# Reassociating the aggregation as (A·X)·W, equal main and mid groups of nine slots, and a last slot whose final loads are contracted directly into rows

A Trainium2 kernel in raw Bass, reviewed for correctness before it was run.

## The reference

~~~python
import numpy as np
import jax
import jax.numpy as jnp
def _softmax(x, axis=-1):
    return jax.nn.softmax(x, axis=axis)
def _gelu(x):
    return jax.nn.gelu(x, approximate=True)
def _silu(x):
    return jax.nn.silu(x)
def _sigmoid(x):
    return jax.nn.sigmoid(x)
def _layernorm(x, axis=-1, eps=1e-05):
    m = jnp.mean(x, axis=axis, keepdims=True)
    v = jnp.var(x, axis=axis, keepdims=True)
    return (x - m) / jnp.sqrt(v + eps)
def _scatter_add(tgt, idx, src, axis=0):
    return tgt.at[idx].add(src)
def _segment_sum(src, seg, n):
    return jax.ops.segment_sum(src, seg, n)
kernel_name = 'mk_adj_resnorm_d1_adj_r2_59a106'
def setup_inputs(seed: int=0):
    np.random.seed(seed)
    _w = jnp.asarray
    def _rec_inputs():
        import jax
        import jax.numpy as jnp
        _gk = jax.random.key(seed)
        x = -0.000929 + 1 * jax.random.normal(jax.random.fold_in(_gk, 1), (8192, 64), jnp.float32)
        _a = jax.random.bernoulli(jax.random.fold_in(_gk, 2), 0.000488281, (8192, 8192))
        _a = jnp.logical_or(_a, jnp.swapaxes(_a, -1, -2))
        _a = jnp.logical_or(_a, jnp.eye(8192, dtype=bool))
        _af = _a.astype(jnp.float32)
        _af = _af * jax.random.uniform(jax.random.fold_in(_gk, 3), (8192, 8192), jnp.float32, 0.05, 6.10351e-05)
        adj = _af
        return (x, adj)
    x, adj = _rec_inputs()
    def _L0_gnn_setup():
        import jax, jax.numpy as jnp
        import numpy as np
        N, D = (8192, 64)
        key = jax.random.key(seed)
        k1, k2, k3, k4 = jax.random.split(key, 4)
        X = jax.random.normal(k1, (N, D), dtype=jnp.float32)
        A_hat = jax.random.uniform(k2, (N, N), dtype=jnp.float32) / N
        w = jax.random.uniform(k3, (N,), dtype=jnp.float32)
        W_agg = jax.random.normal(k4, (D, D), dtype=jnp.float32) * (1.0 / np.sqrt(D))
        return {'X': X, 'A_hat': A_hat, 'w': w, 'W_agg': W_agg}
    _L0_gnn_all = _L0_gnn_setup()
    _L0_gnn_in = {k: v for k, v in _L0_gnn_all.items() if k in ('w', 'W_agg')}
    del _L0_gnn_all
    return {'x': x, 'adj': adj, 'L0_gnn_w': _L0_gnn_in['w'], 'L0_gnn_W_agg': _L0_gnn_in['W_agg']}
def reference(x, adj, L0_gnn_w, L0_gnn_W_agg):
    import jax
    import jax.numpy as jnp
    def _L0_gnn_ref(X, A_hat, w, W_agg):
        import jax, jax.numpy as jnp
        import numpy as np
        N, D = (8192, 64)
        agg = A_hat @ (X @ W_agg)
        aggregated_term = w[:, None] * jax.nn.relu(agg)
        residual_term = (1.0 - w)[:, None] * X
        return aggregated_term + residual_term
    x = _layernorm(x + _L0_gnn_ref(x, adj, L0_gnn_w, L0_gnn_W_agg), axis=-1)
    return x
_drawn_inputs = setup_inputs
def setup_inputs(seed=0):
    import zlib
    import numpy as np
    out = dict(_drawn_inputs(seed))
    spreads = {}
    factors = {}
    for name, (base, spread) in spreads.items():
        noise = np.random.default_rng([zlib.crc32(name.encode()), seed]).standard_normal(out[name].shape)
        drawn = base * np.exp(spread * noise) if base else spread * noise
        out[name] = jnp.asarray(drawn.astype(out[name].dtype))
    for name, factor in factors.items():
        out[name] = (out[name] * factor).astype(out[name].dtype)
    return out
~~~

## The kernel before

This version passed the check below.

~~~python
import concourse.bass as bass
from concourse import mybir
from contextlib import ExitStack
P = 128
D = 64
EPS = 1e-5
HALVES = 1
MAIN_SLOTS = 10
MID_SLOTS = 3
LAST_SLOTS = 1
SUB = 8
RING = 4
MID_LOADS = (8, 8, 8, 8, 8, 8, 8, 5, 3)
LAST_LOADS = (16, 13, 10, 7, 5, 4, 3, 2, 2, 2)
PB = 4
def gnn_residual_layernorm(nc, x, adj_main, adj_mid, adj_last, w, w_agg, out):
    fp32 = mybir.dt.float32
    ALU = mybir.AluOpType
    ACT = mybir.ActivationFunctionType
    AX = mybir.AxisListType
    T = x.shape[0] // P
    G, C = adj_main.shape[:2]
    MID, LAST = G, G + 1
    MID_T0 = G * MAIN_SLOTS
    LAST_T0 = MID_T0 + MID_SLOTS
    COLS = MAIN_SLOTS * P
    HALF = MAIN_SLOTS // 2
    BANKS = 2
    CHUNK = HALF * P // BANKS
    MID_BANKS = -(-MID_SLOTS * P // 512)
    MID_CHUNK = MID_SLOTS * P // MID_BANKS
    BLOCKS = T // 2 // PB
    MID_LOAD0 = G * C
    LAST_LOAD0 = MID_LOAD0 + len(MID_LOADS)
    assert C * SUB == T == sum(MID_LOADS) == sum(LAST_LOADS) and LAST_T0 + LAST_SLOTS == T and C % RING == 0
    DVE_PRE = 2
    DVE_GROUP, VAR_STEP = 7, 6
    LAST_STEP0 = DVE_PRE + LAST * DVE_GROUP
    LAST_VAR_STEP = 4
    def arrivals(load):
        return 16 * (load // RING + 1)
    ctx = ExitStack()
    with ctx:
        def sb(name, shape):
            return ctx.enter_context(nc.sbuf_tensor(name, shape, fp32))
        def psum(name, shape):
            return ctx.enter_context(nc.psum_tensor(name, shape, fp32))
        def sem(name):
            return ctx.enter_context(nc.semaphore(name))
        ring = sb("ring", [P, RING, SUB * COLS])
        xres = sb("xres", [P, T, D])
        xw = sb("xw", [P, T, D])
        xT = sb("xT", [P, 2, PB * P])
        w_sb = sb("w_sb", [P, T])
        two_minus_w = sb("two_minus_w", [P, T])
        wagg2 = sb("wagg2", [P, D])
        ident = sb("ident", [P, P])
        ident2 = sb("ident2", [P, D])
        eps = sb("eps", [P, 1])
        aggT = sb("aggT", [P, HALF * P])
        y = sb("y", [P, MAIN_SLOTS, D])
        sq = sb("sq", [P, MAIN_SLOTS, D])
        rowsum = sb("rowsum", [P, MAIN_SLOTS])
        varsum = sb("varsum", [P, MAIN_SLOTS])
        std = sb("std", [P, MAIN_SLOTS])
        rstd = sb("rstd", [P, MAIN_SLOTS])
        stats = sb("stats", [P, 6])
        mv = sb("mv", [P, 2])
        bank = psum("bank", [P, 8, 512])
        xT_ps = bank[:, 0:2]
        xw_ps = [[bank[:, 2 + 2 * i + h, 0:PB * D].rearrange("p (n d) -> p n d", d=D) for h in range(2)] for i in range(2)]
        acc = bank[:, 2:4]
        mid_acc = bank[:, 4:6]
        last_acc = bank[:, 0]
        rows_ps = bank[:, 6:8].rearrange("p b n -> p (b n)")
        loaded = [sem(f"loaded{r}") for r in range(RING)]
        last_loaded = [sem(f"last_loaded{k}") for k in range(len(LAST_LOADS))]
        slot_free = sem("slot_free")
        x_in, w_in, wagg_in = sem("x_in"), sem("w_in"), sem("wagg_in")
        ident_zero, ident_ready, ident2_ready = sem("ident_zero"), sem("ident_ready"), sem("ident2_ready")
        eps_ready = sem("eps_ready")
        xT_done, xT_copied = sem("xT_done"), sem("xT_copied")
        xw_done, xw_copied = sem("xw_done"), sem("xw_copied")
        last_done = sem("last_done")
        agg_copied = sem("agg_copied")
        rows_done = sem("rows_done")
        dve_step = sem("dve_step")
        std_ready = sem("std_ready")
        out_ready = sem("out_ready")
        stored = sem("stored")
        block = ctx.enter_context(nc.Block())
        @block.sync
        def _(sp):
            sp.dma_start(xres[:], x.rearrange("(p t) d -> p t d", p=P)).then_inc(x_in, 16)
            for c in range(C):
                if c >= RING:
                    sp.wait_ge(slot_free, c - RING + 1)
                sp.dma_start(ring[:, c % RING], adj_main[0, c].rearrange("q s n -> q (s n)")).then_inc(loaded[c % RING], 16)
            with sp.Fori(1, G) as g:
                for c in range(C):
                    sp.wait_ge(slot_free, g * C + (c - RING + 1))
                    sp.dma_start(ring[:, c % RING],
                                 adj_main[bass.ds(g, 1), c].rearrange("o q s n -> (o q) (s n)")).then_inc(loaded[c % RING], 16)
            j = 0
            for i, n in enumerate(MID_LOADS):
                load = MID_LOAD0 + i
                sp.wait_ge(slot_free, load - RING + 1)
                sp.dma_start(ring[:, load % RING, 0:n * MID_SLOTS * P],
                             adj_mid[j // SUB, :, j % SUB:j % SUB + n].rearrange("q s n -> q (s n)")
                             ).then_inc(loaded[load % RING], 16)
                j += n
            sp.wait_ge(slot_free, LAST_LOAD0 - RING + 1)
            j = 0
            for k, n in enumerate(LAST_LOADS):
                sp.dma_start(ring[:, LAST_LOAD0 % RING, j * P:(j + n) * P],
                             adj_last[:, j:j + n].rearrange("q s n -> q (s n)")).then_inc(last_loaded[k], 16)
                j += n
        @block.gpsimd
        def _(pool):
            nc.gpsimd.memset(ident[:], 0.0).then_inc(ident_zero, 1)
            pool.wait_ge(ident_zero, 1)
            nc.gpsimd.affine_select(out=ident[:], in_=ident[:], compare_op=ALU.not_equal, fill=1.0, base=0,
                                    pattern=[[-1, P]], channel_multiplier=1).then_inc(ident_ready, 1)
            nc.gpsimd.memset(eps[:], EPS).then_inc(eps_ready, 1)
        @block.tensor
        def _(pe):
            def transpose_x(b):
                if b >= 2:
                    pe.wait_ge(xT_copied, b - 1)
                for i in range(PB):
                    t = 2 * (b * PB + i)
                    last = nc.tensor.transpose(xT_ps[:, b % 2, i * P:(i + 1) * P],
                                               xres[:, t:t + 2].rearrange("p t d -> p (t d)"), ident[:])
                last.then_inc(xT_done, 1)
            pe.wait_ge(ident_ready, 1)
            pe.wait_ge(x_in, 16)
            transpose_x(0)
            pe.wait_ge(wagg_in, 32)
            for b in range(BLOCKS):
                if b + 1 < BLOCKS:
                    transpose_x(b + 1)
                pe.wait_ge(xT_copied, b + 1)
                if b >= 2:
                    pe.wait_ge(xw_copied, b - 1)
                for i in range(PB):
                    for h in range(2):
                        last = nc.tensor.matmul(xw_ps[b % 2][h][:, i], xT[h * D:(h + 1) * D, b % 2, i * P:(i + 1) * P],
                                                wagg2[h * D:(h + 1) * D, :], start=True, stop=True)
                last.then_inc(xw_done, 1)
            pe.wait_ge(xw_copied, BLOCKS)
            def contract(slot, j0):
                for s in range(SUB):
                    j = j0 + s
                    for b in range(BANKS):
                        for h in range(2):
                            at = s * COLS + (h * BANKS + b) * CHUNK
                            last = nc.tensor.matmul(acc[h * D:(h + 1) * D, b, 0:CHUNK], xw[:, j], ring[:, slot, at:at + CHUNK],
                                                    start=j == 0, stop=j == T - 1)
                last.then_inc(slot_free, 1)
            def turn_back(g):
                pe.wait_ge(agg_copied, g + 1)
                pe.wait_ge(dve_step, g * DVE_GROUP + DVE_PRE)
                for k in range(HALF):
                    last = nc.tensor.transpose(rows_ps[:, k * P:(k + 1) * P], aggT[:, k * P:(k + 1) * P], ident[:])
                last.then_inc(rows_done, 1)
            with pe.Fori(0, G) as g:
                for c in range(C):
                    pe.wait_ge(loaded[c % RING], g * (16 * C // RING) + arrivals(c))
                    contract(c % RING, c * SUB)
                turn_back(g)
            j = 0
            for i, n in enumerate(MID_LOADS):
                load = MID_LOAD0 + i
                pe.wait_ge(loaded[load % RING], arrivals(load))
                for s in range(n):
                    h = (j + s) % 2
                    for b in range(MID_BANKS):
                        at = s * MID_SLOTS * P + b * MID_CHUNK
                        last = nc.tensor.matmul(mid_acc[h * D:(h + 1) * D, b, 0:MID_CHUNK], xw[:, j + s],
                                                ring[:, load % RING, at:at + MID_CHUNK], start=j + s < 2, stop=j + s >= T - 2)
                last.then_inc(slot_free, 1)
                j += n
            j = 0
            for k, n in enumerate(LAST_LOADS):
                pe.wait_ge(last_loaded[k], 16)
                for s in range(n):
                    h = (j + s) % 2
                    last = nc.tensor.matmul(last_acc[h * D:(h + 1) * D, 0:P], xw[:, j + s],
                                            ring[:, LAST_LOAD0 % RING, (j + s) * P:(j + s + 1) * P],
                                            start=j + s < 2, stop=j + s >= T - 2)
                j += n
                if k == 0:
                    pe.wait_ge(ident2_ready, 1)
                    pe.wait_ge(agg_copied, MID + 1)
                    pe.wait_ge(dve_step, MID * DVE_GROUP + DVE_PRE)
                    for i in range(MID_SLOTS):
                        turned = nc.tensor.matmul(rows_ps[:, i * D:(i + 1) * D], aggT[:, i * P:(i + 1) * P], ident2[:],
                                                  start=True, stop=True)
                    turned.then_inc(rows_done, 1)
            last.then_inc(last_done, 1)
            pe.wait_ge(agg_copied, LAST + 1)
            pe.wait_ge(dve_step, MID * DVE_GROUP + DVE_PRE + 1)
            nc.tensor.matmul(rows_ps[:, 0:D], aggT[:, 0:P], ident2[:], start=True, stop=True).then_inc(rows_done, 1)
        @block.scalar
        def _(act):
            for h in range(2):
                act.dma_start(wagg2[h * D:(h + 1) * D, :], w_agg).then_inc(wagg_in, 16)
            act.dma_start(w_sb[:], w.rearrange("(p t) -> p t", p=P)).then_inc(w_in, 16)
            nc.scalar.preload_act_table_set("sqrt_and_others")
            for b in range(BLOCKS):
                act.wait_ge(xT_done, b + 1)
                if b >= 2:
                    act.wait_ge(xw_done, b - 1)
                nc.scalar.copy(xT[:, b % 2], xT_ps[:, b % 2]).then_inc(xT_copied, 1)
            act.wait_ge(eps_ready, 1)
            out_rows = out.rearrange("(p t) d -> p t d", p=P)
            def finish(g, t0, n_slots, var, scale, var_step):
                act.wait_ge(dve_step, var_step)
                nc.scalar.activation(std[:, 0:n_slots], var, ACT.Sqrt, bias=eps[:, 0:1], scale=scale).then_inc(std_ready, 1)
                act.wait_ge(out_ready, g + 1)
                act.dma_start(out_rows[:, bass.ds(t0, n_slots)], xres[:, bass.ds(t0, n_slots)]).then_inc(stored, 16)
            with act.Fori(0, G) as g:
                act.wait_ge(slot_free, g * C + C)
                nc.scalar.activation(aggT[:].rearrange("p (b n) -> p b n", b=BANKS), acc[:, :, 0:CHUNK],
                                     ACT.Relu).then_inc(agg_copied, 1)
                finish(g, g * MAIN_SLOTS, MAIN_SLOTS, varsum[:], 1.0 / D, g * DVE_GROUP + (DVE_PRE + VAR_STEP))
            act.wait_ge(slot_free, LAST_LOAD0)
            nc.scalar.copy(aggT[:, 0:MID_SLOTS * P].rearrange("p (b n) -> p b n", b=MID_BANKS),
                           mid_acc[:, 0:MID_BANKS, 0:MID_CHUNK]).then_inc(agg_copied, 1)
            finish(MID, MID_T0, MID_SLOTS, varsum[:, 0:MID_SLOTS], 1.0 / D, MID * DVE_GROUP + DVE_PRE + VAR_STEP)
            act.wait_ge(last_done, 1)
            nc.scalar.copy(aggT[:, 0:P], last_acc[:, 0:P]).then_inc(agg_copied, 1)
            finish(LAST, LAST_T0, 1, mv[:, 1:2], 1.0, LAST_STEP0 + LAST_VAR_STEP)
            act.wait_ge(stored, 16 * (LAST + 1))
        @block.vector
        def _(dve):
            def step(instruction, count):
                instruction.then_inc(dve_step, 1)
                dve.wait_ge(dve_step, count)
            def over_row(v):
                return v.rearrange("p (n o) -> p n o", o=1).to_broadcast([P, v.shape[1], D])
            dve.wait_ge(ident_ready, 1)
            nc.vector.tensor_tensor(ident2[:], ident[:, 0:D], ident[:, D:P], ALU.add).then_inc(ident2_ready, 1)
            dve.wait_ge(w_in, 16)
            step(nc.vector.tensor_scalar(two_minus_w[:], w_sb[:], -1.0, 2.0, ALU.mult, ALU.add), 1)
            for b in range(BLOCKS):
                dve.wait_ge(xw_done, b + 1)
                for h in range(2):
                    last = nc.vector.tensor_copy(xw[:, 2 * PB * b + h:2 * PB * (b + 1):2], xw_ps[b % 2][h])
                last.then_inc(xw_copied, 1)
            dve.wait_ge(xT_done, BLOCKS)
            step(nc.vector.tensor_tensor(xres[:], xres[:], over_row(two_minus_w[:]), ALU.mult), DVE_PRE)
            def normalise(g, t0, n, base):
                v, s, residual = y[:, 0:n], sq[:, 0:n], xres[:, bass.ds(t0, n)]
                step(nc.vector.tensor_tensor(v, v, residual, ALU.add), base + 2)
                step(nc.vector.tensor_reduce(rowsum[:, 0:n], v, AX.X, ALU.add), base + 3)
                step(nc.vector.scalar_tensor_tensor(out=v, in0=over_row(rowsum[:, 0:n]), scalar=-1.0 / D, in1=v,
                                                    op0=ALU.mult, op1=ALU.add), base + 4)
                step(nc.vector.tensor_tensor(s, v, v, ALU.mult), base + 5)
                step(nc.vector.tensor_reduce(varsum[:, 0:n], s, AX.X, ALU.add), base + VAR_STEP)
                dve.wait_ge(std_ready, g + 1)
                step(nc.vector.reciprocal(rstd[:, 0:n], std[:, 0:n]), base + DVE_GROUP)
                nc.vector.tensor_tensor(residual, v, over_row(rstd[:, 0:n]), ALU.mult).then_inc(out_ready, 1)
            with dve.Fori(0, G) as g:
                base = g * DVE_GROUP + DVE_PRE
                dve.wait_ge(rows_done, g + 1)
                for h in range(2):
                    slots = bass.ds(g * MAIN_SLOTS + h * HALF, HALF)
                    last = nc.vector.tensor_tensor(
                        y[:, h * HALF:(h + 1) * HALF],
                        rows_ps[:, 0:MAIN_SLOTS * D].rearrange("p (k h d) -> p h k d", h=2, d=D)[:, h],
                        over_row(w_sb[:, slots]), ALU.mult)
                step(last, base + 1)
                normalise(g, g * MAIN_SLOTS, MAIN_SLOTS, base)
            base = MID * DVE_GROUP + DVE_PRE
            dve.wait_ge(rows_done, MID + 1)
            step(nc.vector.scalar_tensor_tensor(out=y[:, 0:MID_SLOTS],
                                                in0=rows_ps[:, 0:MID_SLOTS * D].rearrange("p (n d) -> p n d", d=D),
                                                scalar=0.0, in1=over_row(w_sb[:, MID_T0:LAST_T0]),
                                                op0=ALU.max, op1=ALU.mult), base + 1)
            normalise(MID, MID_T0, MID_SLOTS, base)
            v, t = y[:, 0], LAST_T0
            dve.wait_ge(rows_done, LAST + 1)
            step(nc.vector.tensor_scalar(v, rows_ps[:, 0:D], 0.0, w_sb[:, t:t + 1], ALU.max, ALU.mult), LAST_STEP0 + 1)
            step(nc.vector.tensor_tensor(v, v, xres[:, t], ALU.add), LAST_STEP0 + 2)
            step(nc.vector.bn_stats(stats[:], v), LAST_STEP0 + 3)
            step(nc.vector.bn_aggr(mv[:], stats[:]), LAST_STEP0 + LAST_VAR_STEP)
            dve.wait_ge(std_ready, LAST + 1)
            step(nc.vector.reciprocal(rstd[:, 0:1], std[:, 0:1]), LAST_STEP0 + 5)
            nc.vector.tensor_scalar(xres[:, t], v, mv[:, 0:1], rstd[:, 0:1], ALU.subtract, ALU.mult).then_inc(out_ready, 1)
def kernel(x, adj, L0_gnn_w, L0_gnn_W_agg):
    import numpy as np
    import concourse.bacc as bacc
    from concourse.bass_utils import run_bass_kernel_spmd
    n = x.shape[0]
    t = n // P
    c = t // SUB
    g = (t - MID_SLOTS - LAST_SLOTS) // MAIN_SLOTS
    mid_t0 = g * MAIN_SLOTS
    last_t0 = mid_t0 + MID_SLOTS
    a = np.asarray(adj).reshape(P, t, P, t)
    main = a[:, :mid_t0].reshape(P, g, MAIN_SLOTS // HALVES, HALVES, P, c, SUB).transpose(1, 5, 4, 6, 3, 2, 0)
    mid = a[:, mid_t0:last_t0].reshape(P, MID_SLOTS // HALVES, HALVES, P, c, SUB).transpose(4, 3, 5, 2, 1, 0)
    last = a[:, last_t0:].reshape(P, LAST_SLOTS // HALVES, HALVES, P, t).transpose(3, 4, 2, 1, 0)
    arrays = {
        "x_dram": np.ascontiguousarray(x),
        "adj_main_dram": np.ascontiguousarray(main).reshape(g, c, P, SUB, MAIN_SLOTS * P),
        "adj_mid_dram": np.ascontiguousarray(mid).reshape(c, P, SUB, MID_SLOTS * P),
        "adj_last_dram": np.ascontiguousarray(last).reshape(P, t, LAST_SLOTS * P),
        "w_dram": np.ascontiguousarray(L0_gnn_w),
        "w_agg_dram": np.ascontiguousarray(L0_gnn_W_agg),
    }
    nc = bacc.Bacc("TRN2", target_bir_lowering=False, num_devices=1)
    args = [nc.dram_tensor(name, v.shape, mybir.dt.from_np(v.dtype), kind="ExternalInput").ap() for name, v in arrays.items()]
    out = nc.dram_tensor("out_dram", x.shape, mybir.dt.float32, kind="ExternalOutput").ap()
    gnn_residual_layernorm(nc, *args, out)
    r = run_bass_kernel_spmd(nc, [arrays], core_ids=[0])
    return r.results[0]["out_dram"]
~~~

## The change

The kernel drops the up-front product X·W over all 64 column blocks. It contracts the adjacency with raw `x_sb`, even blocks on partitions 0–63 and odd blocks on 64–127, and applies `wagg2` when each group is turned back to rows, so one matmul per slot sums the halves, applies W and transposes. Mid becomes a seventh group of the same nine-slot shape, with its final load split into four pieces. For the single last slot, only the final six blocks get a precomputed `xw`; they are multiplied directly into the output rows, so little work remains after the last bytes arrive.

~~~diff
--- before.py
+++ after.py
@@ -4,16 +4,16 @@
 P = 128
 D = 64
 EPS = 1e-5
 HALVES = 1
-MAIN_SLOTS = 10
-MID_SLOTS = 3
+MAIN_SLOTS = 9
+MID_SLOTS = 9
 LAST_SLOTS = 1
 SUB = 8
 RING = 4
-MID_LOADS = (8, 8, 8, 8, 8, 8, 8, 5, 3)
+MAIN_TAIL = (2, 2, 2, 2)
 LAST_LOADS = (16, 13, 10, 7, 5, 4, 3, 2, 2, 2)
-PB = 4
+DIRECT_LOADS = 3
 def gnn_residual_layernorm(nc, x, adj_main, adj_mid, adj_last, w, w_agg, out):
     fp32 = mybir.dt.float32
     ALU = mybir.AluOpType
     ACT = mybir.ActivationFunctionType
@@ -23,17 +23,14 @@
     MID, LAST = G, G + 1
     MID_T0 = G * MAIN_SLOTS
     LAST_T0 = MID_T0 + MID_SLOTS
     COLS = MAIN_SLOTS * P
-    HALF = MAIN_SLOTS // 2
-    BANKS = 2
-    CHUNK = HALF * P // BANKS
-    MID_BANKS = -(-MID_SLOTS * P // 512)
-    MID_CHUNK = MID_SLOTS * P // MID_BANKS
-    BLOCKS = T // 2 // PB
-    MID_LOAD0 = G * C
-    LAST_LOAD0 = MID_LOAD0 + len(MID_LOADS)
-    assert C * SUB == T == sum(MID_LOADS) == sum(LAST_LOADS) and LAST_T0 + LAST_SLOTS == T and C % RING == 0
+    BANKS = 3
+    CHUNK = COLS // BANKS
+    DIRECT_J0 = T - sum(LAST_LOADS[-DIRECT_LOADS:])
+    PAIRS = (T - DIRECT_J0) // 2
+    assert C * SUB == T == sum(LAST_LOADS) and LAST_T0 + LAST_SLOTS == T and C % RING == 0
+    assert DIRECT_J0 % 2 == 0 and sum(MAIN_TAIL) == SUB and MID_SLOTS == MAIN_SLOTS
     DVE_PRE = 2
     DVE_GROUP, VAR_STEP = 7, 6
     LAST_STEP0 = DVE_PRE + LAST * DVE_GROUP
     LAST_VAR_STEP = 4
@@ -47,18 +44,18 @@
             return ctx.enter_context(nc.psum_tensor(name, shape, fp32))
         def sem(name):
             return ctx.enter_context(nc.semaphore(name))
         ring = sb("ring", [P, RING, SUB * COLS])
-        xres = sb("xres", [P, T, D])
-        xw = sb("xw", [P, T, D])
-        xT = sb("xT", [P, 2, PB * P])
+        x_sb = sb("x_sb", [P, T, D])
+        res = sb("res", [P, T, D])
+        xT = sb("xT", [P, PAIRS * P])
+        xw = sb("xw", [P, PAIRS, 2, D])
         w_sb = sb("w_sb", [P, T])
         two_minus_w = sb("two_minus_w", [P, T])
         wagg2 = sb("wagg2", [P, D])
         ident = sb("ident", [P, P])
-        ident2 = sb("ident2", [P, D])
         eps = sb("eps", [P, 1])
-        aggT = sb("aggT", [P, HALF * P])
+        aggT = sb("aggT", [P, COLS])
         y = sb("y", [P, MAIN_SLOTS, D])
         sq = sb("sq", [P, MAIN_SLOTS, D])
         rowsum = sb("rowsum", [P, MAIN_SLOTS])
         varsum = sb("varsum", [P, MAIN_SLOTS])
@@ -66,19 +63,20 @@
         rstd = sb("rstd", [P, MAIN_SLOTS])
         stats = sb("stats", [P, 6])
         mv = sb("mv", [P, 2])
         bank = psum("bank", [P, 8, 512])
-        xT_ps = bank[:, 0:2]
-        xw_ps = [[bank[:, 2 + 2 * i + h, 0:PB * D].rearrange("p (n d) -> p n d", d=D) for h in range(2)] for i in range(2)]
-        acc = bank[:, 2:4]
-        mid_acc = bank[:, 4:6]
-        last_acc = bank[:, 0]
+        acc = bank[:, 0:BANKS]
+        last_acc = bank[:, 3]
+        last_rows = bank[:, 4, 0:D]
+        xT_ps = bank[:, 3, 0:PAIRS * P]
+        xw_ps = [bank[:, 4 + h, 0:PAIRS * D].rearrange("p (n d) -> p n d", d=D) for h in range(2)]
         rows_ps = bank[:, 6:8].rearrange("p b n -> p (b n)")
         loaded = [sem(f"loaded{r}") for r in range(RING)]
+        main_tail_loaded = [sem(f"main_tail_loaded{k}") for k in range(len(MAIN_TAIL))]
         last_loaded = [sem(f"last_loaded{k}") for k in range(len(LAST_LOADS))]
         slot_free = sem("slot_free")
         x_in, w_in, wagg_in = sem("x_in"), sem("w_in"), sem("wagg_in")
-        ident_zero, ident_ready, ident2_ready = sem("ident_zero"), sem("ident_ready"), sem("ident2_ready")
+        ident_zero, ident_ready = sem("ident_zero"), sem("ident_ready")
         eps_ready = sem("eps_ready")
         xT_done, xT_copied = sem("xT_done"), sem("xT_copied")
         xw_done, xw_copied = sem("xw_done"), sem("xw_copied")
         last_done = sem("last_done")
@@ -90,9 +88,10 @@
         stored = sem("stored")
         block = ctx.enter_context(nc.Block())
         @block.sync
         def _(sp):
-            sp.dma_start(xres[:], x.rearrange("(p t) d -> p t d", p=P)).then_inc(x_in, 16)
+            sp.dma_start(x_sb[:], x.rearrange("(p t) d -> p t d", p=P)).then_inc(x_in, 16)
+            sp.dma_start(w_sb[:], w.rearrange("(p t) -> p t", p=P)).then_inc(w_in, 16)
             for c in range(C):
                 if c >= RING:
                     sp.wait_ge(slot_free, c - RING + 1)
                 sp.dma_start(ring[:, c % RING], adj_main[0, c].rearrange("q s n -> q (s n)")).then_inc(loaded[c % RING], 16)
@@ -100,20 +99,21 @@
                 for c in range(C):
                     sp.wait_ge(slot_free, g * C + (c - RING + 1))
                     sp.dma_start(ring[:, c % RING],
                                  adj_main[bass.ds(g, 1), c].rearrange("o q s n -> (o q) (s n)")).then_inc(loaded[c % RING], 16)
-            j = 0
-            for i, n in enumerate(MID_LOADS):
-                load = MID_LOAD0 + i
-                sp.wait_ge(slot_free, load - RING + 1)
-                sp.dma_start(ring[:, load % RING, 0:n * MID_SLOTS * P],
-                             adj_mid[j // SUB, :, j % SUB:j % SUB + n].rearrange("q s n -> q (s n)")
-                             ).then_inc(loaded[load % RING], 16)
-                j += n
-            sp.wait_ge(slot_free, LAST_LOAD0 - RING + 1)
+            for c in range(C - 1):
+                sp.wait_ge(slot_free, MID * C + c - RING + 1)
+                sp.dma_start(ring[:, c % RING], adj_mid[c].rearrange("q s n -> q (s n)")).then_inc(loaded[c % RING], 16)
+            sp.wait_ge(slot_free, LAST * C - RING)
+            s = 0
+            for k, n in enumerate(MAIN_TAIL):
+                sp.dma_start(ring[:, RING - 1, s * COLS:(s + n) * COLS],
+                             adj_mid[C - 1, :, s:s + n].rearrange("q s n -> q (s n)")).then_inc(main_tail_loaded[k], 16)
+                s += n
+            sp.wait_ge(slot_free, LAST * C - RING + 1)
             j = 0
             for k, n in enumerate(LAST_LOADS):
-                sp.dma_start(ring[:, LAST_LOAD0 % RING, j * P:(j + n) * P],
+                sp.dma_start(ring[:, 0, j * P:(j + n) * P],
                              adj_last[:, j:j + n].rearrange("q s n -> q (s n)")).then_inc(last_loaded[k], 16)
                 j += n
         @block.gpsimd
         def _(pool):
@@ -123,112 +123,93 @@
                                     pattern=[[-1, P]], channel_multiplier=1).then_inc(ident_ready, 1)
             nc.gpsimd.memset(eps[:], EPS).then_inc(eps_ready, 1)
         @block.tensor
         def _(pe):
-            def transpose_x(b):
-                if b >= 2:
-                    pe.wait_ge(xT_copied, b - 1)
-                for i in range(PB):
-                    t = 2 * (b * PB + i)
-                    last = nc.tensor.transpose(xT_ps[:, b % 2, i * P:(i + 1) * P],
-                                               xres[:, t:t + 2].rearrange("p t d -> p (t d)"), ident[:])
-                last.then_inc(xT_done, 1)
             pe.wait_ge(ident_ready, 1)
             pe.wait_ge(x_in, 16)
-            transpose_x(0)
+            for i in range(PAIRS):
+                j = DIRECT_J0 + 2 * i
+                last = nc.tensor.transpose(xT_ps[:, i * P:(i + 1) * P], x_sb[:, j:j + 2].rearrange("p t d -> p (t d)"), ident[:])
+            last.then_inc(xT_done, 1)
             pe.wait_ge(wagg_in, 32)
-            for b in range(BLOCKS):
-                if b + 1 < BLOCKS:
-                    transpose_x(b + 1)
-                pe.wait_ge(xT_copied, b + 1)
-                if b >= 2:
-                    pe.wait_ge(xw_copied, b - 1)
-                for i in range(PB):
-                    for h in range(2):
-                        last = nc.tensor.matmul(xw_ps[b % 2][h][:, i], xT[h * D:(h + 1) * D, b % 2, i * P:(i + 1) * P],
-                                                wagg2[h * D:(h + 1) * D, :], start=True, stop=True)
-                last.then_inc(xw_done, 1)
-            pe.wait_ge(xw_copied, BLOCKS)
-            def contract(slot, j0):
-                for s in range(SUB):
-                    j = j0 + s
+            pe.wait_ge(xT_copied, 1)
+            for i in range(PAIRS):
+                for h in range(2):
+                    last = nc.tensor.matmul(xw_ps[h][:, i], xT[h * D:(h + 1) * D, i * P:(i + 1) * P], wagg2[h * D:(h + 1) * D, :],
+                                            start=True, stop=True)
+            last.then_inc(xw_done, 1)
+            def contract(slot, j0, s0, n):
+                for s in range(s0, s0 + n, 2):
                     for b in range(BANKS):
                         for h in range(2):
-                            at = s * COLS + (h * BANKS + b) * CHUNK
-                            last = nc.tensor.matmul(acc[h * D:(h + 1) * D, b, 0:CHUNK], xw[:, j], ring[:, slot, at:at + CHUNK],
-                                                    start=j == 0, stop=j == T - 1)
-                last.then_inc(slot_free, 1)
+                            j = j0 + s + h
+                            at = (s + h) * COLS + b * CHUNK
+                            last = nc.tensor.matmul(acc[h * D:(h + 1) * D, b, 0:CHUNK], x_sb[:, j], ring[:, slot, at:at + CHUNK],
+                                                    start=j < 2, stop=j >= T - 2)
+                return last
             def turn_back(g):
                 pe.wait_ge(agg_copied, g + 1)
                 pe.wait_ge(dve_step, g * DVE_GROUP + DVE_PRE)
-                for k in range(HALF):
-                    last = nc.tensor.transpose(rows_ps[:, k * P:(k + 1) * P], aggT[:, k * P:(k + 1) * P], ident[:])
+                for i in range(MAIN_SLOTS):
+                    last = nc.tensor.matmul(rows_ps[:, i * D:(i + 1) * D], aggT[:, i * P:(i + 1) * P], wagg2[:],
+                                            start=True, stop=True)
                 last.then_inc(rows_done, 1)
             with pe.Fori(0, G) as g:
                 for c in range(C):
                     pe.wait_ge(loaded[c % RING], g * (16 * C // RING) + arrivals(c))
-                    contract(c % RING, c * SUB)
+                    contract(c % RING, c * SUB, 0, SUB).then_inc(slot_free, 1)
                 turn_back(g)
+            for c in range(C - 1):
+                pe.wait_ge(loaded[c % RING], arrivals(MID * C + c))
+                contract(c % RING, c * SUB, 0, SUB).then_inc(slot_free, 1)
+            s = 0
+            for k, n in enumerate(MAIN_TAIL):
+                pe.wait_ge(main_tail_loaded[k], 16)
+                last = contract(RING - 1, T - SUB, s, n)
+                s += n
+            last.then_inc(slot_free, 1)
             j = 0
-            for i, n in enumerate(MID_LOADS):
-                load = MID_LOAD0 + i
-                pe.wait_ge(loaded[load % RING], arrivals(load))
-                for s in range(n):
-                    h = (j + s) % 2
-                    for b in range(MID_BANKS):
-                        at = s * MID_SLOTS * P + b * MID_CHUNK
-                        last = nc.tensor.matmul(mid_acc[h * D:(h + 1) * D, b, 0:MID_CHUNK], xw[:, j + s],
-                                                ring[:, load % RING, at:at + MID_CHUNK], start=j + s < 2, stop=j + s >= T - 2)
-                last.then_inc(slot_free, 1)
-                j += n
-            j = 0
-            for k, n in enumerate(LAST_LOADS):
+            for k, n in enumerate(LAST_LOADS[:-DIRECT_LOADS]):
                 pe.wait_ge(last_loaded[k], 16)
                 for s in range(n):
                     h = (j + s) % 2
-                    last = nc.tensor.matmul(last_acc[h * D:(h + 1) * D, 0:P], xw[:, j + s],
-                                            ring[:, LAST_LOAD0 % RING, (j + s) * P:(j + s + 1) * P],
-                                            start=j + s < 2, stop=j + s >= T - 2)
+                    last = nc.tensor.matmul(last_acc[h * D:(h + 1) * D, 0:P], x_sb[:, j + s],
+                                            ring[:, 0, (j + s) * P:(j + s + 1) * P],
+                                            start=j + s < 2, stop=j + s >= DIRECT_J0 - 2)
                 j += n
                 if k == 0:
-                    pe.wait_ge(ident2_ready, 1)
-                    pe.wait_ge(agg_copied, MID + 1)
-                    pe.wait_ge(dve_step, MID * DVE_GROUP + DVE_PRE)
-                    for i in range(MID_SLOTS):
-                        turned = nc.tensor.matmul(rows_ps[:, i * D:(i + 1) * D], aggT[:, i * P:(i + 1) * P], ident2[:],
-                                                  start=True, stop=True)
-                    turned.then_inc(rows_done, 1)
+                    turn_back(MID)
             last.then_inc(last_done, 1)
-            pe.wait_ge(agg_copied, LAST + 1)
-            pe.wait_ge(dve_step, MID * DVE_GROUP + DVE_PRE + 1)
-            nc.tensor.matmul(rows_ps[:, 0:D], aggT[:, 0:P], ident2[:], start=True, stop=True).then_inc(rows_done, 1)
+            pe.wait_ge(xw_copied, 1)
+            for k, n in enumerate(LAST_LOADS[-DIRECT_LOADS:]):
+                pe.wait_ge(last_loaded[len(LAST_LOADS) - DIRECT_LOADS + k], 16)
+                if k == DIRECT_LOADS - 1:
+                    pe.wait_ge(agg_copied, LAST + 1)
+                    nc.tensor.matmul(last_rows, aggT[:, 0:P], wagg2[:], start=False, stop=False)
+                for s in range(n):
+                    last = nc.tensor.matmul(last_rows, ring[:, 0, (j + s) * P:(j + s + 1) * P],
+                                            xw[:, (j + s - DIRECT_J0) // 2, (j + s) % 2],
+                                            start=j + s == DIRECT_J0, stop=j + s == T - 1)
+                j += n
+            last.then_inc(rows_done, 1)
         @block.scalar
         def _(act):
             for h in range(2):
                 act.dma_start(wagg2[h * D:(h + 1) * D, :], w_agg).then_inc(wagg_in, 16)
-            act.dma_start(w_sb[:], w.rearrange("(p t) -> p t", p=P)).then_inc(w_in, 16)
             nc.scalar.preload_act_table_set("sqrt_and_others")
-            for b in range(BLOCKS):
-                act.wait_ge(xT_done, b + 1)
-                if b >= 2:
-                    act.wait_ge(xw_done, b - 1)
-                nc.scalar.copy(xT[:, b % 2], xT_ps[:, b % 2]).then_inc(xT_copied, 1)
+            act.wait_ge(xT_done, 1)
+            nc.scalar.copy(xT[:], xT_ps).then_inc(xT_copied, 1)
             act.wait_ge(eps_ready, 1)
             out_rows = out.rearrange("(p t) d -> p t d", p=P)
             def finish(g, t0, n_slots, var, scale, var_step):
                 act.wait_ge(dve_step, var_step)
                 nc.scalar.activation(std[:, 0:n_slots], var, ACT.Sqrt, bias=eps[:, 0:1], scale=scale).then_inc(std_ready, 1)
                 act.wait_ge(out_ready, g + 1)
-                act.dma_start(out_rows[:, bass.ds(t0, n_slots)], xres[:, bass.ds(t0, n_slots)]).then_inc(stored, 16)
-            with act.Fori(0, G) as g:
+                act.dma_start(out_rows[:, bass.ds(t0, n_slots)], res[:, bass.ds(t0, n_slots)]).then_inc(stored, 16)
+            with act.Fori(0, LAST) as g:
                 act.wait_ge(slot_free, g * C + C)
-                nc.scalar.activation(aggT[:].rearrange("p (b n) -> p b n", b=BANKS), acc[:, :, 0:CHUNK],
-                                     ACT.Relu).then_inc(agg_copied, 1)
+                nc.scalar.copy(aggT[:].rearrange("p (b n) -> p b n", b=BANKS), acc[:, :, 0:CHUNK]).then_inc(agg_copied, 1)
                 finish(g, g * MAIN_SLOTS, MAIN_SLOTS, varsum[:], 1.0 / D, g * DVE_GROUP + (DVE_PRE + VAR_STEP))
-            act.wait_ge(slot_free, LAST_LOAD0)
-            nc.scalar.copy(aggT[:, 0:MID_SLOTS * P].rearrange("p (b n) -> p b n", b=MID_BANKS),
-                           mid_acc[:, 0:MID_BANKS, 0:MID_CHUNK]).then_inc(agg_copied, 1)
-            finish(MID, MID_T0, MID_SLOTS, varsum[:, 0:MID_SLOTS], 1.0 / D, MID * DVE_GROUP + DVE_PRE + VAR_STEP)
             act.wait_ge(last_done, 1)
             nc.scalar.copy(aggT[:, 0:P], last_acc[:, 0:P]).then_inc(agg_copied, 1)
             finish(LAST, LAST_T0, 1, mv[:, 1:2], 1.0, LAST_STEP0 + LAST_VAR_STEP)
             act.wait_ge(stored, 16 * (LAST + 1))
@@ -238,21 +219,18 @@
                 instruction.then_inc(dve_step, 1)
                 dve.wait_ge(dve_step, count)
             def over_row(v):
                 return v.rearrange("p (n o) -> p n o", o=1).to_broadcast([P, v.shape[1], D])
-            dve.wait_ge(ident_ready, 1)
-            nc.vector.tensor_tensor(ident2[:], ident[:, 0:D], ident[:, D:P], ALU.add).then_inc(ident2_ready, 1)
+            dve.wait_ge(xw_done, 1)
+            for h in range(2):
+                last = nc.vector.tensor_copy(xw[:, :, h], xw_ps[h])
+            last.then_inc(xw_copied, 1)
             dve.wait_ge(w_in, 16)
             step(nc.vector.tensor_scalar(two_minus_w[:], w_sb[:], -1.0, 2.0, ALU.mult, ALU.add), 1)
-            for b in range(BLOCKS):
-                dve.wait_ge(xw_done, b + 1)
-                for h in range(2):
-                    last = nc.vector.tensor_copy(xw[:, 2 * PB * b + h:2 * PB * (b + 1):2], xw_ps[b % 2][h])
-                last.then_inc(xw_copied, 1)
-            dve.wait_ge(xT_done, BLOCKS)
-            step(nc.vector.tensor_tensor(xres[:], xres[:], over_row(two_minus_w[:]), ALU.mult), DVE_PRE)
+            dve.wait_ge(x_in, 16)
+            step(nc.vector.tensor_tensor(res[:], x_sb[:], over_row(two_minus_w[:]), ALU.mult), DVE_PRE)
             def normalise(g, t0, n, base):
-                v, s, residual = y[:, 0:n], sq[:, 0:n], xres[:, bass.ds(t0, n)]
+                v, s, residual = y[:, 0:n], sq[:, 0:n], res[:, bass.ds(t0, n)]
                 step(nc.vector.tensor_tensor(v, v, residual, ALU.add), base + 2)
                 step(nc.vector.tensor_reduce(rowsum[:, 0:n], v, AX.X, ALU.add), base + 3)
                 step(nc.vector.scalar_tensor_tensor(out=v, in0=over_row(rowsum[:, 0:n]), scalar=-1.0 / D, in1=v,
                                                     op0=ALU.mult, op1=ALU.add), base + 4)
@@ -260,35 +238,25 @@
                 step(nc.vector.tensor_reduce(varsum[:, 0:n], s, AX.X, ALU.add), base + VAR_STEP)
                 dve.wait_ge(std_ready, g + 1)
                 step(nc.vector.reciprocal(rstd[:, 0:n], std[:, 0:n]), base + DVE_GROUP)
                 nc.vector.tensor_tensor(residual, v, over_row(rstd[:, 0:n]), ALU.mult).then_inc(out_ready, 1)
-            with dve.Fori(0, G) as g:
+            with dve.Fori(0, LAST) as g:
                 base = g * DVE_GROUP + DVE_PRE
                 dve.wait_ge(rows_done, g + 1)
-                for h in range(2):
-                    slots = bass.ds(g * MAIN_SLOTS + h * HALF, HALF)
-                    last = nc.vector.tensor_tensor(
-                        y[:, h * HALF:(h + 1) * HALF],
-                        rows_ps[:, 0:MAIN_SLOTS * D].rearrange("p (k h d) -> p h k d", h=2, d=D)[:, h],
-                        over_row(w_sb[:, slots]), ALU.mult)
-                step(last, base + 1)
+                step(nc.vector.scalar_tensor_tensor(out=y[:],
+                                                    in0=rows_ps[:, 0:MAIN_SLOTS * D].rearrange("p (n d) -> p n d", d=D),
+                                                    scalar=0.0, in1=over_row(w_sb[:, bass.ds(g * MAIN_SLOTS, MAIN_SLOTS)]),
+                                                    op0=ALU.max, op1=ALU.mult), base + 1)
                 normalise(g, g * MAIN_SLOTS, MAIN_SLOTS, base)
-            base = MID * DVE_GROUP + DVE_PRE
-            dve.wait_ge(rows_done, MID + 1)
-            step(nc.vector.scalar_tensor_tensor(out=y[:, 0:MID_SLOTS],
-                                                in0=rows_ps[:, 0:MID_SLOTS * D].rearrange("p (n d) -> p n d", d=D),
-                                                scalar=0.0, in1=over_row(w_sb[:, MID_T0:LAST_T0]),
-                                                op0=ALU.max, op1=ALU.mult), base + 1)
-            normalise(MID, MID_T0, MID_SLOTS, base)
             v, t = y[:, 0], LAST_T0
             dve.wait_ge(rows_done, LAST + 1)
-            step(nc.vector.tensor_scalar(v, rows_ps[:, 0:D], 0.0, w_sb[:, t:t + 1], ALU.max, ALU.mult), LAST_STEP0 + 1)
-            step(nc.vector.tensor_tensor(v, v, xres[:, t], ALU.add), LAST_STEP0 + 2)
+            step(nc.vector.tensor_scalar(v, last_rows, 0.0, w_sb[:, t:t + 1], ALU.max, ALU.mult), LAST_STEP0 + 1)
+            step(nc.vector.tensor_tensor(v, v, res[:, t], ALU.add), LAST_STEP0 + 2)
             step(nc.vector.bn_stats(stats[:], v), LAST_STEP0 + 3)
             step(nc.vector.bn_aggr(mv[:], stats[:]), LAST_STEP0 + LAST_VAR_STEP)
             dve.wait_ge(std_ready, LAST + 1)
             step(nc.vector.reciprocal(rstd[:, 0:1], std[:, 0:1]), LAST_STEP0 + 5)
-            nc.vector.tensor_scalar(xres[:, t], v, mv[:, 0:1], rstd[:, 0:1], ALU.subtract, ALU.mult).then_inc(out_ready, 1)
+            nc.vector.tensor_scalar(res[:, t], v, mv[:, 0:1], rstd[:, 0:1], ALU.subtract, ALU.mult).then_inc(out_ready, 1)
 def kernel(x, adj, L0_gnn_w, L0_gnn_W_agg):
     import numpy as np
     import concourse.bacc as bacc
     from concourse.bass_utils import run_bass_kernel_spmd
~~~

## The check

The check is the build for the chip, then a run in the instruction-level simulator with its race detector on. The run must end, and the outputs must be finite and agree with the reference within bounds. The ways it can end:

A. it passes
B. a data race: two accesses to the same memory (SBUF, PSUM or DRAM) that nothing orders, a PSUM bank conflict among them
C. a semaphore race: a wait that different increments can meet, or an increment or clear that is not ordered with a wait and can change what the wait sees
D. deadlock or hang: instructions wait on each other for ever, whether the build finds the cycle, the simulator stops, or the run times out
E. NaN or inf turns up in an output or on the way
F. wrong values: finite, but they differ from the reference by more than the check allows
G. a read of memory that was never written or still holds another tile's data, or an access out of bounds
H. the build refuses the kernel: no space, an operand or instruction that the hardware rules do not allow, or a check of the builder such as low-precision accumulation
I. the chip stops the program with an error

## The review, before the run

**Sizes.** T=64, C=8, G=(64−9−1)//9=6, MID=6, LAST=7, COLS=1152, CHUNK=384, DIRECT_J0=58, PAIRS=3. The asserts hold: `LAST_LOADS` sums to 64, the tail to 8, and 63+1=64. `ring` falls from 160 to 144 KiB per partition. The total is about 190 KiB, less than the version that built.

**Algebra.** `acc` holds X^T·A^T for even j on partitions 0–63 and odd j on 64–127. `matmul(rows_ps[...], aggT[...], wagg2[:])` contracts all 128 partitions against W stacked twice, giving (A·X)·W per slot. Relu moves after W as `op0=ALU.max`, and the ACT step becomes a plain copy, as it must. `res` is (2−w)·x. The host transposes still put (s, slot, p) on the columns that `at=(s + h) * COLS + b * CHUNK` reads.

**Ring.** Load L needs `slot_free` ≥ L−3.
- Main and mid waits match this.
- The tail is load 55 in slot 3; it waits for 56−4=52.
- The last loads go to slot 0 after 53, when load 52 has been consumed.
- Columns reach 8192 of 9216.
- `loaded` arrivals for mid are 16·13 and 16·14, continuing the 12 per slot from main.
- Tail and last pieces each have their own semaphore, and a reused `loaded[r]` never has two DMAs in flight.

**Counts.** `slot_free` ends at 48+7+1=56, which is ACT's g=6 wait. `agg_copied` reaches 7+1 and `rows_done` 6+1+1. `dve_step` is 2+7·7=51 at LAST_STEP0. `stored` ends at 128.

**PSUM.**
- Banks 0–2 (`acc`): ACT reads them after `slot_free`. In the loop PE stops at `pe.wait_ge(agg_copied, g + 1)` before overwriting. After mid, PE moves on to bank 3, which ACT is not reading.
- Bank 3: the `xT_ps` read is ordered before `last_acc` by `pe.wait_ge(xT_copied, 1)`. ACT's read of `last_acc` follows `last_done`, while PE then writes only bank 4.
- Bank 4: DVE's read of `xw_ps[0]` precedes `last_rows` through `pe.wait_ge(xw_copied, 1)`.
- Banks 6–7: the next turn-back waits for `dve_step` ≥ 7g+2, after the previous row read. Slot 8 starts at column 512, so no matmul crosses a bank.

**Accumulation flags.** `start=j < 2` opens each half in its own quadrants. `last_acc` covers j=0..57, starting at 0 and 1 and stopping at 56 and 57. `last_rows` starts at 58, adds the `aggT` product with `start=False`, and stops at 63. No other group touches bank 4 meanwhile. The Trainium skill's PSUM page ties the cleared bits to bank and quadrants, which fits this use.

**`aggT` reuse.** ACT's next write waits on contractions that follow `turn_back(g)` in PE order. The last-slot write waits on `last_done`, which follows `turn_back(MID)`. PE reads it again only after `agg_copied` ≥ 8.

**Deadlock.** `turn_back(MID)` needs `agg_copied` 7 and `dve_step` 44, where DVE group 5 ends. Neither depends on later PE work. The last copy needs group 6 finished, whose rows PE has already issued.

**Initialisation.** The three transposes fill all 384 columns copied to `xT`. `xw` is indexed by (j−58)//2 and parity, matching the pair transposes. Both halves of `last_acc` are written. `x_sb` is never modified, so DVE forming `res` beside PE reads is safe.

**Least trusted place.** The direct tail of the last slot packs together bank reuse, a mid-group `start=False` product and `aggT` reuse. Each is closed by a wait above. Second is the looped `scalar_tensor_tensor` with a register offset in `in1`. The old kernel used that broadcast operand form in a looped `tensor_tensor`, and the instruction itself outside a dynamic offset.

A 89%, B 3%, C 1%, D 1%, E 0.5%, F 2%, G 1%, H 2%, I 0.5%.

Forecast: A

## The result

The version passed the check. It also gave the right result on a Trainium2 chip.

## Why

The accumulation and the reused buffers are the riskiest parts. Each is held by a line of code. The slips named below were not run.

**Raw x as the stationary operand.** `contract` now reads `x_sb[:, j]` in every group, so x must stay unchanged to the end. The old code scaled `xres` in place. The new code writes `res[:]` from `x_sb[:]`, and every later write goes to `res`. Keeping the in-place product would have let DVE change x under PE's reads: a race, and wrong sums.

**Moving W past the sum.** The even blocks land on partitions 0–63 of `acc` and the odd ones on 64–127, and `wagg2` holds W twice. A 128-deep product of `aggT` with `wagg2[:]` therefore adds the halves and applies W at once. ReLU had to move after W: ACT now uses `nc.scalar.copy`, and DVE applies `op0=ALU.max`. A Relu left on `acc` would have clipped the even and odd half-sums of A·X and given finite wrong values.

**Start flags.** `start=j < 2` opens each half once per bank. The halves lie in different quadrants, and the Trainium skill's PSUM page says a start clears bits only in the quadrants written. In bank 4 the group starts at j = 58. The `aggT` product joins with `start=False` after 58 to 61, and 62 and 63 follow. `start=True` there would have lost the four earlier blocks.

**Ring handover.** Six main groups use loads 0–47, and mid uses 48–55.
- Load 55 sits in slot 3, last held by load 51. SP waits for `LAST * C - RING` = 52.
- The last loads use slot 0, last held by load 52. SP waits for 53. One less would have let them overwrite load 52 while PE might still read it.
- The four tail pieces have their own semaphores and give one `slot_free` increment, so the count ends at 56. That is the value ACT awaits on its seventh trip. An increment per piece would have let ACT copy `acc` early.

**Reuse of `aggT`.** In the loop, PE's `turn_back(g)` precedes the matmuls whose `slot_free` increments release ACT's next copy. For the last slot, `turn_back(MID)` comes after the first last load. The matmul carrying `last_done` comes later in PE's order, and ACT waits for it. PE then waits for `agg_copied` 8 before reading.

**Reuse of PSUM banks.** Bank 3 first holds `xT_ps`; `pe.wait_ge(xT_copied, 1)` precedes any write to `last_acc`. Bank 4 first holds `xw_ps[0]`; `pe.wait_ge(xw_copied, 1)` precedes `last_rows`. That increment sits on the second DVE copy, which follows the bank 4 copy in DVE's queue, as in the version that passed before. Because `last_rows` is outside banks 6 and 7, the last slot no longer needs the old wait on DVE's mid read. For the loop, `turn_back` waits for `dve_step` 7g + 2, when the previous group's steps have ended.

**DVE counts.** Two opening steps and seven groups of seven give 51, which is `LAST_STEP0`. The seven trips of `Fori(0, LAST)` on ACT and DVE match six looped PE groups plus the unrolled mid.

The evidence is one passing check and a correct chip run. It does not show which waits are individually needed, how wide the numerical margin is after the sums were regrouped, or whether the change made the kernel faster.

## On a chip

A simulator pass leaves open whether the silicon's accumulate bits behave as modelled where two halves share a bank and where a group takes a `start=False` product in the middle; the PSUM skill page describes bits kept per quadrant and column, and bits left over from earlier kernels. Here the chip run also gave the right result, so in that run the output of this version was right; nothing is shown about timing.

## The review in hindsight

The forecast was right. The deciding work was counting rather than recognising patterns: "`slot_free` ends at 48+7+1=56, which is ACT's g=6 wait", and the ring waits of 52 for load 55 and 53 for the last loads. The second deciding step was the treatment of `aggT` and bank 4, where the review followed PE's program order from `turn_back(MID)` to `last_done`.

One ordering was passed over. `y` is read by the closing multiply of one group and rewritten by the first product of the next, and `dve_step` does not count that multiply. A chain through the other engines separates the two: ACT's `finish` waits for `out_ready` before ACT's next copy to `aggT`, PE's next rows wait for that copy's `agg_copied`, and DVE waits for `rows_done` before the rewrite. The earlier version has the same chain and passed; the omission did not affect the result. The review also did not say that `xw_copied` sits on the copy out of bank 5 while the bank reused is 4; DVE's order covers that.

## What to carry to other kernels

When a product is regrouped, check that each nonlinearity moved to the right side of it and that operands now read for the whole run are no longer updated in place. When a last buffer is split into pieces, count the release increments again and match each reuse wait to the load that last held the slot. When a PSUM bank is given a second role, find the wait that ends its first role, and check that only the first matmul of each group has the start flag and that no other group is still open in the same bank and quadrants when it is issued.
